# A change to a kernel

A Trainium2 kernel in raw Bass. Each change is traced through the code before it is run; then its result is given, and at the end why.

## The inputs

The reference program's inputs, by name, type and shape:

~~~text
L0_attn_X: float32 [32, 256, 128]
L0_attn_Wq: float32 [128, 1024]
L0_attn_bq: float32 [1024]
L0_attn_Wk: float32 [128, 1024]
L0_attn_Wv: float32 [128, 1024]
L0_attn_Wproj: float32 [1024, 128]
L0_attn_bproj: float32 [128]
L0_attn_Wr: float32 [128, 160]
L0_attn_br: float32 [160]
L0_attn_b_nd: float32 [10, 128]
L0_ffn_router_w: float32 [8, 128]
L0_ffn_w1: float32 [8, 512, 128]
L0_ffn_b1: float32 [8, 512]
L0_ffn_w2: float32 [8, 128, 512]
L0_ffn_b2: float32 [8, 128]
~~~

## The kernel

This version passes the check below. Parts that the changes do not touch are left out, as marked.

~~~python
from contextlib import ExitStack
import concourse.bass as bass
from concourse import mybir
ALU = mybir.AluOpType
ACT = mybir.ActivationFunctionType
AX_X = mybir.AxisListType.X
F32 = mybir.dt.float32
F32R = mybir.dt.float32r
U32 = mybir.dt.uint32
I32 = mybir.dt.int32
P = 128
BANK = 512
NEG = -1.0e9
BIG = 3.0e38
EPS = 1e-5
def at(start, size):
    return slice(start, start + size) if isinstance(start, int) else bass.ds(start, size)
def here(i, h, heads, start):
    return heads if h >= 0 else not isinstance(i, int) or i > start
def wait_from(engine, semaphore, value):
    if not isinstance(value, int) or value > 0:
        engine.wait_ge(semaphore, value)
def wait_apart(engine, semaphore, value, met):
    if isinstance(value, int):
        wait_from(engine, semaphore, value)
    else:
        value = engine.to_reg(value)
        engine.wait_ge(met, 1)
        engine.wait_ge(semaphore, value)
def build(nc, X, Wq, bq, Wk, Wv, Wproj, bproj, Wr, br, b_nd, router_w, w1, b1, w2, b2, out):
    B, T, E = X.shape
    NB, WIN = b_nd.shape
    H = Wr.shape[1] // NB
    DQ = Wq.shape[1] // H
    NX, FF, _ = w1.shape
    TILES = B * T // P
    PAIRS = H // 2
    FC = FF // P
    BLOCKS = B * T // BANK
    PER = BANK // P
    TOP = 2
    PLACES = (TOP * B * T - NX) // BANK + NX
    HALF = B // 2
    GROUPS = H // PER
    RS = 3 * PER * NB
    SCALE = 1.0 / float(DQ) ** 0.5
    QB = 4
    assert E == P and WIN == P and T == 2 * P and 2 * DQ == P and FC == 4 and NX == 8 and H == 16
    ctx = ExitStack()
    with ctx:
        top = [((nc.sbuf_base + 31) // 32) * 32]
        def sb(name, shape, dt=F32):
            size = 4
            for n in shape[1:]:
                size *= n
            t = nc.alloc_sbuf_tensor_at(name, shape, dt, offset=top[0])
            top[0] += (size + 31) // 32 * 32
            return t
        def sem(name):
            return ctx.enter_context(nc.semaphore(name))
        acc = sb("acc", [P, TILES, E])
        xnT = sb("xnT", [P, B * T])
        wm_hi = sb("wm_hi", [P, H, P], F32R)
        wm_lo = sb("wm_lo", [P, H, P], F32R)
        wr_hi = sb("wr_hi", [P, GROUPS * RS], F32R)
        wr_lo = sb("wr_lo", [P, GROUPS * RS], F32R)
        basis = sb("basis", [RS, BANK], F32R)
# ... lines 68 to 151 left out
        val = sb("val", [P, 2, H * DQ])
        br_rep = sb("br_rep", [NB, H, P])
        gst = sb("gst", [P, 2, BANK])
        xg_hi = sb("xg_hi", [P, T], F32R)
        xg_lo = sb("xg_lo", [P, T], F32R)
        xq_hi = sb("xq_hi", [P, 2 * T], F32R)
        xq_lo = sb("xq_lo", [P, 2 * T], F32R)
        r_hi = sb("r_hi", [RS, BANK], F32R)
        rT = sb("rT", [RS, 2, BANK], F32R)
        qry = sb("qry", [P, QB, P])
        qry_hi = sb("qry_hi", [P, QB, P], F32R)
        qry_lo = sb("qry_lo", [P, QB, P], F32R)
# ... lines 164 to 174 left out
        gbias = sb("gbias", [P, H * P])
        assert top[0] - H * P * 4 - PER * TOP * 4 - (TOP + 1) * PER * E * 4 >= experts_end
        assert top[0] <= nc.sbuf_usable_end, top[0]
        ps = ctx.enter_context(nc.psum_tensor("ps", [P, 8, BANK], F32))
        ROW = 2 * P
        skew = nc.dram_tensor("skew", [2 * H * P * ROW], F32)
        xn_d = nc.dram_tensor("xn_d", [B * T, E], F32)
        x_place = nc.dram_tensor("x_place", [PLACES * BANK, E], F32)
        y_place = nc.dram_tensor("y_place", [PLACES * BANK, E], F32)
        w1_d = nc.dram_tensor("w1_d", [NX, P, ROW1], F32)
        w2_d = nc.dram_tensor("w2_d", [NX, P, ROW2], F32)
        def skew_rows(tile, head, count, first, size, pitch):
            return bass.AP(skew, (tile * H + head) * P * ROW + first,
                           [[pitch, P], [P * ROW, count], [1, size]])
# ... lines 189 to 250 left out
        val_made = sem("val_made")
        g_staged = sem("g_staged")
        r_high = sem("r_high")
        r_made = sem("r_made")
        skew_out = [sem(f"skew_out{n}") for n in range(2)]
        skew_in = [sem(f"skew_in{u}") for u in range(2 * GROUPS)]
        q_psum = sem("q_psum")
        q_made = sem("q_made")
        q_low = sem("q_low")
# ... lines 260 to 271 left out
        PREP = [("w2", NX, False), ("small", 5, False), ("wq", 2, False), ("wk", 2, False),
                ("brev", 1, False), ("qbias", 2, False), ("wm", 4, True), ("w1", NX, True)]
        FIRST, SPLITS_BEFORE = {}, []
        n = s = 0
        for name, count, split in PREP:
# ... lines 277 to 281 left out
        PREP_GROUPS, PREP_SPLITS = n, s
        RING = 4
        XT_BANK, LGT_BANK, LG_BANK = (4, 5), 6, 7
        H_BANK, Y_BANK, XB_BANK = (0, 1, 2, 3), (4, 5), (6, 7)
        Q_BANK, S_BANK, PT_BANK, HEAD_BANK, MISC_BANK, OUT_BANK = (0, 1), (2, 3), 4, 5, 6, 7
        UNITS = [(0, "v", 0, 0, 0), (1, "v", 0, 1, 0), (2, "g", 3, 0, 0), (3, "g", 3, 1, 0), (4, "v", 1, 0, 0),
                 (5, "v", 1, 1, 0), (8, "r", 0, 0, 1), (9, "r", 1, 0, 1), (10, "g", 0, 0, 1), (11, "g", 0, 1, 1),
                 (12, "g", 1, 0, 1), (13, "g", 1, 1, 1), (14, "g", 2, 0, 1), (15, "g", 2, 1, 1)]
        START = [("r", k, 0) for k in range(2)] + [("g", g, t) for g in range(GROUPS - 1) for t in range(2)]
        LAG = 6
        LAST_OWN = 6
        G_UNITS = 2 * GROUPS
        def wm_heads(w, k):
            a = 8 * (k // 2)
            return w[:, a:a + 8, :].rearrange("p (n two) e -> p two n e", two=2)[:, k % 2, :, :]
        def bank4(g):
            return ps[:, g % RING, :].rearrange("p (n e) -> p n e", n=4)
# ... lines 299 to 333 left out
            def keep_rows(k, u):
                wait_apart(sp, xn_made, k + 1, w2_in)
                sp.dma_start(xn_v[:, at(PER * k, PER), :], xn[:, u, :, :]).then_inc(xn_out[u], 16)
# ... lines 337 to 350 left out
            def write_unit(k, g, t):
                wait_apart(sp, g_staged, k + 1, filled)
                sp.dma_start(skew_rows(t, PER * g, PER, 0, P, ROW),
                             gst[:, t, :].rearrange("p (h j) -> p h j", h=PER)
                             ).then_inc(skew_out[t], 16)
            def read_unit(i, g, t):
                wait_apart(sp, skew_out[t], (i * GROUPS + g + 1) * 16, filled)
                wait_apart(sp, logit_made, i * H + PER * (g + 1) - H, filled)
                if t == 0:
                    dst, src = extra[:, PER * g:PER * g + PER, 0:P], skew_rows(0, PER * g, PER, P - 1, P, ROW - 1)
                else:
                    dst, src = extra[:, PER * g:PER * g + PER, P:3 * P], skew_rows(1, PER * g, PER, -1, 2 * P, ROW - 1)
                sp.dma_start(dst, src).then_inc(skew_in[2 * g + t], 16)
            def positions(i, groups):
                last = None
                for g in groups:
                    for t in range(2):
                        wait_apart(sp, skew_in[2 * g + t], i * 16, filled)
                        write_unit(i * G_UNITS + 2 * g + t, g, t)
                        if last:
                            read_unit(i, *last)
                        last = (g, t)
                read_unit(i, *last)
            def fetch_rows(i):
                wait_apart(sp, spread, i * (PER * TOP * 16), filled)
                sp.dma_start(xrow[:, :, :], xn_v[:, at(PER * i, PER), :]).then_inc(xrow_in, 16)
            def spread_body(i):
                positions(i, [GROUPS - 1])
                fetch_rows(i)
                positions(i + 1, range(GROUPS - 1))
# ... lines 381 to 389 left out
            def first_weights(b, u, k):
                wait_apart(sp, hid_made, (b - 1) * FC, filled)
                e = sp.value_load(owner[0:1, at(b, 1)], min_val=0, max_val=NX - 1)
                sp.dma_start(w1b[:, u, :].bitcast(F32), w1_d[bass.ds(e, 1), :, :].rearrange("a p c -> p (a c)")
                             ).then_inc(w1b_in[u], 16)
            def second_weights(b, u, k):
                wait_apart(sp, y_made, b - 1, filled)
                e = sp.value_load(owner[0:1, at(b, 1)], min_val=0, max_val=NX - 1)
                sp.dma_start(w2b[:, u, :], w2_d[bass.ds(e, 1), :, :].rearrange("a p c -> p (a c)")
                             ).then_inc(w2b_in[u], 16)
            xp_v = x_place[:, :].rearrange("(u p) e -> p u e", p=P)
            yp_v = y_place[:, :].rearrange("(u p) e -> p u e", p=P)
            def block_rows(b, u, k):
                wait_apart(sp, xb_psum, b - 1, filled)
                sp.dma_start(placed[:, u, :, :], xp_v[:, at(PER * b, PER), :]).then_inc(rows_in[u], 16)
            def block_out(b, u, k):
                wait_apart(sp, y_made, b + 1, filled)
                sp.dma_start(yp_v[:, at(PER * b, PER), :], yrow[:, u, :, :]).then_inc(y_out[u], 16)
            def experts(b, u, k):
                second_weights(b, u, k)
                if not isinstance(b, int) or b + 1 < PLACES:
                    first_weights(b + 1, 1 - u, None)
                if not isinstance(b, int) or b + 2 < PLACES:
                    block_rows(b + 2, u, None)
                if not isinstance(b, int) or b > 0:
                    block_out(b - 1, 1 - u, None)
# ... lines 416 to 429 left out
            def store(n):
                sp.wait_ge(added, TOP * (n + 1))
                wait_apart(sp, attn_added, n + HALF + 1, filled)
                sp.dma_start(out_v[:, at(PER * n, PER), :], acc[:, at(PER * n, PER), :]).then_inc(out_done, 16)
# ... lines 434 to 445 left out
        def _(pool):
# ... lines 447 to 481 left out
            def split(i, hi, lo, made):
                nc.gpsimd.tensor_copy(hi, xnT[:, at(i * T, T)]).then_inc(made, 1)
                wait_apart(pool, made, 2 * i + 1, const_made)
                nc.gpsimd.tensor_tensor(lo, xnT[:, at(i * T, T)], hi.bitcast(F32), ALU.subtract).then_inc(made, 1)
            def split_q(i):
                half = at((i % 2) * T, T)
                split(i, xq_hi[:, half], xq_lo[:, half], xq_made)
            table_x = x_place[:, :]
            table_y = y_place[:, :]
            def move_row(i, n):
                t, k = n // TOP, n % TOP
                index = bass.IndirectOffsetOnAxis(at_now[:, t, k:k + 1], 0)
                if i is FORTH:
                    nc.gpsimd.indirect_dma_start(table_x, index, xrow[:, t, :], None).then_inc(spread, 16)
                else:
                    nc.gpsimd.indirect_dma_start(yget[:, t, k, :], None, table_y, index).then_inc(fetched, 16)
            def sequence(i, way, start, heads=True, more=True):
                for j in range(H if heads else LAG):
                    h = j - 2
                    if here(i, h, heads, start):
                        wait_apart(pool, inv_made, i * H + h + 1, const_made)
                        nc.gpsimd.tensor_scalar(prob[:, h % 4, 0:P], prob[:, h % 4, 0:P], inv[:, h % 4, 0:1], 1.0,
                                                ALU.mult, ALU.mult).then_inc(norm_made, 1)
                        nc.gpsimd.tensor_scalar(prob[:, h % 4, P:], prob[:, h % 4, P:], inv[:, h % 4, 1:2], 1.0,
                                                ALU.mult, ALU.mult).then_inc(norm_made, 1)
                    if j == 2 and more:
                        wait_apart(pool, s_psum, i * H, const_made)
                        split_q(i + 1)
                    if j == 6 and more:
                        wait_apart(pool, misc_psum, len(START) + i * len(UNITS) + LAST_OWN, const_made)
                        split(i + 1, xg_hi[:, :], xg_lo[:, :], xg_made)
                    if j == 8 and heads:
                        if way is FORTH:
                            wait_apart(pool, spread, i * (PER * TOP * 16), const_made)
                            first_tile = i * PER
                        else:
                            wait_apart(pool, added, TOP * (i - HALF), const_made)
                            first_tile = (i - HALF) * PER
                        nc.gpsimd.tensor_copy(at_now[:, :, :], place[:, at(first_tile, PER), :]).then_inc(at_made, 1)
                        if way is FORTH:
                            wait_apart(pool, xrow_in, (i + 1) * 16, const_made)
                        wait_apart(pool, at_made, i + 1, const_made)
                    if j >= 8 and heads:
                        move_row(way, j - 8)
            FORTH, BACK = "forth", "back"
# ... lines 527 to 539 left out
        def _(act):
            def prep_copy(g, dst, src, scale=1.0):
                act.wait_ge(prep_made, g + 1)
                nc.scalar.activation(dst, src, ACT.Copy, scale=scale).then_inc(prep_high, 1)
            def bank(g, parts=P, cols=BANK):
                return ps[0:parts, g % RING, 0:cols]
            g = FIRST["w2"]
# ... lines 547 to 561 left out
            for k in range(4):
                prep_copy(FIRST["wm"] + k, wm_heads(wm_hi, k), bank4(FIRST["wm"] + k), -SCALE)
            act.wait_ge(var_ready, 1)
            nc.scalar.activation(std[:, :], var[:, :], ACT.Sqrt).then_inc(std_ready, 1)
            for k in range(2):
                act.wait_ge(xnT_psum, k + 1)
                nc.scalar.copy(xnT[:, k * BANK:(k + 1) * BANK], ps[:, XT_BANK[k % 2], :]).then_inc(xnT_made, 1)
            with act.Fori(1, BLOCKS // 2) as kk:
                for u in range(2):
                    act.wait_ge(xnT_psum, 2 * kk + (u + 1))
                    nc.scalar.copy(xnT[:, at((2 * kk + u) * BANK, BANK)],
                                   ps[:, XT_BANK[u], :]).then_inc(xnT_made, 1)
            for u in range(2):
                act.wait_ge(xn_out[u], BLOCKS // 2 * 16)
            for e in range(NX):
                prep_copy(FIRST["w1"] + e, w1s[:, e, 0:FF], bank(FIRST["w1"] + e))
            act.wait_ge(route, 1)
            nc.scalar.activation(ex[:, :], m2[:, :], ACT.Exp).then_inc(route_exp, 1)
            for k in range(GROUPS):
                act.wait_ge(gb_psum, k + 1)
                nc.scalar.copy(gbias[:, k * BANK:(k + 1) * BANK], ps[:, k % 4, :]).then_inc(gb_made, 1)
            def values(count, half, tile):
                act.wait_ge(misc_psum, count + 1)
                nc.scalar.copy(val[:, tile, half * BANK:(half + 1) * BANK], ps[:, MISC_BANK, :]).then_inc(val_made, 1)
            def queries(i, h):
                act.wait_ge(q_psum, i * H + h + 1)
                wait_from(act, s_psum, i * H + h - QB + 1)
                for a, dst in enumerate((qry, qry_hi)):
                    ins = nc.scalar.activation(dst[:, h % QB, :], ps[:, Q_BANK[h % 2], a * P:(a + 1) * P],
                                               ACT.Identity, bias=qbias[:, h % 2, h // 2:h // 2 + 1])
                ins.then_inc(q_made, 1)
            def weights(count, before):
                act.wait_ge(misc_psum, count + 1)
                wait_from(act, r_made, before)
                nc.scalar.copy(r_hi[:, :], ps[0:RS, MISC_BANK, :]).then_inc(r_high, 1)
            def sequence(i, start, heads=True, more=True):
                for j in range(H if heads else LAG):
                    if heads and (j + 1 < H or more):
                        queries(i if j + 1 < H else i + 1, (j + 1) % H)
                    for n, (slot, kind, half, tile, ahead) in enumerate(UNITS):
                        if slot == j and kind == "v" and heads and (more or not ahead):
                            wait_from(act, head_psum, (i + ahead - 1) * PAIRS + (half + 1) * PAIRS // 2)
                            values(len(START) + i * len(UNITS) + n, half, tile)
                        if slot == j and kind == "r" and heads and more:
                            weights(len(START) + i * len(UNITS) + n, (i + 1) * 2 + half)
                    h = j - 1
                    if here(i, h, heads, start):
                        act.wait_ge(logit_made, i * H + h + 1)
                        wait_from(act, pT_psum, i * H + h - 3)
                        for t, (a, b) in enumerate(((0, P), (P, 3 * P))):
                            nc.scalar.activation(prob[:, h % 4, a:b], logit[:, h % 2, a:b], ACT.Exp, scale=-1.0,
                                                 bias=low[:, h % 2, t:t + 1],
                                                 accum_out=total[:, h % 4, t:t + 1]).then_inc(prob_made, 1)
                    h = j - 4
                    if here(i, h, heads, start) and h % 2:
                        pair = h // 2
                        act.wait_ge(head_psum, i * PAIRS + (pair + 1))
                        wait_from(act, out_psum, i * PAIRS + (pair - 1))
                        nc.scalar.copy(headT[:, pair % 2, :], ps[:, HEAD_BANK, 0:T]).then_inc(head_made, 1)
            def experts(b, u, k):
                if not isinstance(b, int) or b + 1 < PLACES:
                    high_part(b + 1, 1 - u)
                for c in range(FC):
                    if c == 0:
                        wait_from(act, y_psum, b - 1)
                        act.wait_ge(w1b_in[u], 16 * k + 16)
                    act.wait_ge(hid_psum, b * FC + c + 1)
                    nc.scalar.activation(hid[:, u, c, :], ps[:, H_BANK[c], :], ACT.Gelu,
                                         bias=w1b[:, u, 2 * FF + c:2 * FF + c + 1].bitcast(F32)).then_inc(hid_made, 1)
            def high_part(b, u):
                act.wait_ge(xb_psum, b + 1)
                wait_from(act, hid_psum, (b - 1) * FC)
                nc.scalar.copy(xb_hi[:, u, :], ps[:, XB_BANK[u], :]).then_inc(xb_high, 1)
            for s0 in (0, HALF):
                s1 = s0 + HALF
                for k in range(2):
                    weights(s0 * len(UNITS) + k, s0 * 2 + k)
                queries(s0, 0)
                sequence(s0, s0)
                with act.Fori(s0 + 1, s1 - 1) as i:
                    sequence(i, s0)
                sequence(s1 - 1, s0, more=False)
# ... lines 644 to 654 left out
        def _(dve):
            chain = [0]
            def link(ins):
                chain[0] += 1
                ins.then_inc(route_chain, 1)
                dve.wait_ge(route_chain, chain[0])
            GRP = 8
            for q in range(4):
                dve.wait_ge(x_in[q], 16)
                with dve.Fori(2 * q, 2 * q + 2) as s:
                    for n in range(GRP):
                        ins = nc.vector.bn_stats(stats[:, at(GRP * s + n, 1), :].rearrange("p a b -> p (a b)"),
                                                 acc[:, at(GRP * s + n, 1), :].rearrange("p a b -> p (a b)"))
                    ins.then_inc(stats_made, 1)
            dve.wait_ge(stats_made, TILES // GRP)
            mean_e, dev_e, mean_o, dev_o = (stats[:, :, n] for n in (1, 2, 4, 5))
# ... lines 671 to 676 left out
            link(nc.vector.scalar_tensor_tensor(out=var[:, :], in0=var[:, :], scalar=1.0 / E, in1=std[:, :],
                                                op0=ALU.mult, op1=ALU.add))
            nc.vector.tensor_scalar(var[:, :], var[:, :], EPS, None, ALU.add).then_inc(var_ready, 1)
            def low_part(g, dst, hi, src, scale):
                dve.wait_ge(prep_high, g + 1)
                nc.vector.scalar_tensor_tensor(out=dst, in0=src, scalar=scale, in1=hi, op0=ALU.mult,
                                               op1=ALU.subtract).then_inc(prep_low, 1)
# ... lines 684 to 701 left out
            def norm_block(k, u, half):
                wait_from(dve, xnT_psum, k - 1)
                wait_from(dve, xn_out[u], half * 16)
                for n in range(PER):
                    ins = nc.vector.tensor_scalar(
                        xn[:, u, n, :], acc[:, at(PER * k + n, 1), :].rearrange("p a b -> p (a b)"),
                        mean[:, at(PER * k + n, 1)], rstd[:, at(PER * k + n, 1)],
                        ALU.subtract, ALU.mult)
                ins.then_inc(xn_made, 1)
            def logits_T(k):
                dve.wait_ge(lgT_psum, k + 1)
                wait_from(dve, lg_psum, k)
                nc.vector.tensor_copy(lgT[:, :], ps[0:NX, LGT_BANK, :]).then_inc(lgT_made, 1)
            def logits(k):
                dve.wait_ge(lg_psum, k + 1)
                nc.vector.tensor_copy(lg[:, at(PER * k, PER), :],
                                      ps[:, LG_BANK, 0:PER * NX].rearrange("p (t e) -> p t e", t=PER)
                                      ).then_inc(lg_made, 1)
# ... lines 720 to 739 left out
            def over(v):
                return v[:, :].unsqueeze(2).broadcast_to(wide)
# ... lines 742 to 798 left out
            dve.wait_ge(bproj_added, BLOCKS)
            nc.vector.tensor_tensor(wtop[:, :, 1], ex[:, :], wtop[:, :, 0], ALU.mult).then_inc(route, 1)
            dve.wait_ge(route, 2)
            dve.wait_ge(w_stored, 32)
            nc.vector.tensor_copy(br_rep[:, :, :], brT[:, :].unsqueeze(2).broadcast_to([NB, H, P])).then_inc(rep_made, 1)
            def positions(count, i, g, t):
                dve.wait_ge(misc_psum, count + 1)
                wait_from(dve, skew_out[t], (i * GROUPS + g) * 16)
                nc.vector.tensor_tensor(gst[:, t, :], ps[:, MISC_BANK, :], gbias[:, g * BANK:(g + 1) * BANK],
                                        ALU.add).then_inc(g_staged, 1)
            def queries(i, h):
                dve.wait_ge(q_made, i * H + h + 1)
                nc.vector.scalar_tensor_tensor(out=qry_lo[:, h % QB, :], in0=ps[:, Q_BANK[h % 2], P:T],
                                               scalar=qbias[:, h % 2, h // 2:h // 2 + 1],
                                               in1=qry_hi[:, h % QB, :].bitcast(F32),
                                               op0=ALU.add, op1=ALU.subtract).then_inc(q_low, 1)
            def weights(count, before, k):
                dve.wait_ge(misc_psum, count + 1)
                dve.wait_ge(r_high, before + 1)
                nc.vector.scalar_tensor_tensor(out=rT[:, k, :], in0=r_hi[:, :].bitcast(F32), scalar=minus_low[0:RS, :],
                                               in1=ps[0:RS, MISC_BANK, :], op0=ALU.mult, op1=ALU.add
                                               ).then_inc(r_made, 1)
            dve.wait_ge(gb_made, GROUPS)
            dve.wait_ge(mask_made, 2)
            def sequence(i, start, heads=True, more=True):
                for j in range(H if heads else LAG):
                    for n, (slot, kind, g, t, ahead) in enumerate(UNITS):
                        if slot == j and kind == "g" and heads and (more or not ahead):
                            positions(len(START) + i * len(UNITS) + n, i + ahead, g, t)
                        if slot == j and kind == "r" and heads and more:
                            weights(len(START) + i * len(UNITS) + n, (i + 1) * 2 + g, g)
                    h = j - 2
                    if here(i, h, heads, start):
                        dve.wait_ge(prob_made, 2 * (i * H + h + 1))
                        wait_from(dve, norm_made, 2 * (i * H + h - 3))
                        nc.vector.reciprocal(inv[:, h % 4, :], total[:, h % 4, :]).then_inc(inv_made, 1)
                    h = j - 1
                    if here(i, h, heads, start):
                        wait_apart(dve, s_psum, i * H + h + 1, const_made)
                        wait_apart(dve, prob_made, 2 * (i * H + h - 1), const_made)
                        if h >= 0 and h % PER == 0:
                            wait_apart(dve, skew_in[2 * (h // PER)], (i + 1) * 16, const_made)
                            dve.wait_ge(skew_in[2 * (h // PER) + 1], (i + 1) * 16)
                        for t, (a, b) in enumerate(((0, P), (P, 3 * P))):
                            ins = nc.vector.tensor_tensor_reduce(
                                out=logit[:, h % 2, a:b], in0=ps[:, S_BANK[h % 2], a:b], in1=extra[:, h % H, a:b],
                                scale=1.0, scalar=BIG, op0=ALU.add, op1=ALU.min, accum_out=low[:, h % 2, t:t + 1])
                        ins.then_inc(logit_made, 1)
                    if heads and (j + 1 < H or more):
                        queries(i if j + 1 < H else i + 1, (j + 1) % H)
                    h = j - 3
                    if here(i, h, heads, start):
                        dve.wait_ge(pT_psum, i * H + h + 1)
                        wait_from(dve, head_psum, i * PAIRS + (h // 2 - 1))
                        nc.vector.tensor_copy(probT[:, h % 4, :], ps[:, PT_BANK, 0:3 * P]).then_inc(pT_made, 1)
                    if j == LAG - 1 and here(i, -1, heads, start):
                        dve.wait_ge(out_psum, i * PAIRS)
                        x = acc[:, at(2 * (i - 1), 2), :]
                        nc.vector.tensor_tensor(x, ps[:, OUT_BANK, 0:2 * E].rearrange("p (t e) -> p t e", t=2), x,
                                                ALU.add).then_inc(attn_added, 1)
                    if j in (LAG, LAG + 2) and start == HALF and here(i, -1, heads, start):
                        add_rows(i - HALF - 1, (j - LAG) // 2)
            def add_rows(n, k):
                if k == 0:
                    wait_from(dve, fetched, (n + 1) * (PER * TOP * 16))
                    dve.wait_ge(attn_added, n + HALF + 1)
                else:
                    dve.wait_ge(added, TOP * n + 1)
                for t in range(PER):
                    x = acc[:, at(PER * n + t, 1), :].rearrange("p a b -> p (a b)")
                    ins = nc.vector.scalar_tensor_tensor(out=x, in0=yget[:, t, k, :],
                                                         scalar=wtop[:, at(PER * n + t, 1), k], in1=x,
                                                         op0=ALU.mult, op1=ALU.add)
                ins.then_inc(added, 1)
            def low_x(b, u):
                dve.wait_ge(xb_high, b + 1)
                wait_from(dve, hid_psum, (b - 1) * FC)
                nc.vector.tensor_tensor(xb_lo[:, u, :], ps[:, XB_BANK[u], :], xb_hi[:, u, :].bitcast(F32),
                                        ALU.subtract).then_inc(xb_low, 1)
            def block_y(b, u, k):
                dve.wait_ge(y_psum, b + 1)
                wait_from(dve, y_out[u], k * 16)
                nc.vector.tensor_tensor(yrow[:, u, :, :], ps[:, Y_BANK[u], :].rearrange("p (t e) -> p t e", t=PER),
                                        w2b[:, u, FF:ROW2].unsqueeze(1).broadcast_to([P, PER, E]),
                                        ALU.add).then_inc(y_made, 1)
            def experts(b, u, k):
                if not isinstance(b, int) or b + 1 < PLACES:
                    low_x(b + 1, 1 - u)
                if not isinstance(b, int) or b > 0:
                    block_y(b - 1, 1 - u, k if u == 1 else k - 1)
            for s0 in (0, HALF):
                s1 = s0 + HALF
                for n, (kind, g, t) in enumerate(START):
                    if kind == "g":
                        positions(s0 * len(UNITS) + n, s0, g, t)
                    else:
                        weights(s0 * len(UNITS) + n, s0 * 2 + g, g)
                queries(s0, 0)
                sequence(s0, s0)
                with dve.Fori(s0 + 1, s1 - 1) as i:
                    sequence(i, s0)
                sequence(s1 - 1, s0, more=False)
# ... lines 901 to 914 left out
        def _(pe):
            def room(g):
                if g >= RING:
                    pe.wait_ge(prep_high, g - RING + 1)
                    done = SPLITS_BEFORE[g - RING + 1]
                    if done:
                        pe.wait_ge(prep_low, done)
                return g % RING
            pe.wait_ge(const_made, 4)
            pe.wait_ge(w2_in, 16)
            for e in range(NX):
                b = room(FIRST["w2"] + e)
                for c in range(FC):
                    mm = nc.tensor.transpose(ps[:, b, c * P:(c + 1) * P], stage[:, FC * e + c, :], ident[:, :])
                mm.then_inc(prep_made, 1)
            pe.wait_ge(small_in, 112)
            for k, (src, rows, cols) in enumerate(((rw_r, NX, E), (b_r, NB, WIN), (b1_r, NX * FC, P), (bq_r, PAIRS, P),
                                                   (br_r, H, NB))):
                b = room(FIRST["small"] + k)
                nc.tensor.transpose(ps[0:cols, b, 0:rows], src[:, :], ident[0:rows, 0:rows]).then_inc(prep_made, 1)
            pe.wait_ge(attn_in, 80)
            for w, src in (("wq", wq_r), ("wk", wk_r)):
# ... lines 937 to 961 left out
            def turn(k, u):
                pe.wait_ge(xn_made, k + 1)
                wait_from(pe, xnT_made, k - 1)
                for n in range(PER):
                    mm = nc.tensor.transpose(ps[:, XT_BANK[u], n * P:(n + 1) * P], xn[:, u, n, :], ident[:, :])
                mm.then_inc(xnT_psum, 1)
            def router(k):
                pe.wait_ge(xnT_made, k + 1)
                wait_from(pe, lgT_made, k)
                nc.tensor.matmul(ps[0:NX, LGT_BANK, :], rwT[:, :], xnT[:, at(k * BANK, BANK)],
                                 start=True, stop=True).then_inc(lgT_psum, 1)
            def router_back(k):
                wait_apart(pe, lgT_made, k + 1, const_made)
                wait_apart(pe, lg_made, k, const_made)
                for n in range(PER):
                    mm = nc.tensor.transpose(ps[:, LG_BANK, n * NX:(n + 1) * NX], lgT[:, n * P:(n + 1) * P],
                                             ident[0:NX, 0:NX])
                mm.then_inc(lg_psum, 1)
# ... lines 980 to 983 left out
            def router_pair(kk):
                for u in range(2):
                    router_back(2 * kk + (u - 2))
                    turn(2 * kk + u, u)
                    router(2 * kk + (u - 1))
# ... lines 989 to 1002 left out
            def product(dst, parts, start=True, stop=True):
                (a_hi, a_lo), (b_hi, b_lo) = parts
                nc.tensor.matmul(dst, a_hi, b_hi, start=start, stop=False)
                nc.tensor.matmul(dst, a_hi, b_lo, start=False, stop=False)
                return nc.tensor.matmul(dst, a_lo, b_hi, start=False, stop=stop)
# ... lines 1008 to 1012 left out
            def turn_x(b, u, k):
                pe.wait_ge(rows_in[u], 16 * k + 16)
                wait_from(pe, xb_low, b - 1)
                for t in range(PER):
                    mm = nc.tensor.transpose(ps[:, XB_BANK[u], t * P:(t + 1) * P], placed[:, u, t, :], ident[:, :])
                mm.then_inc(xb_psum, 1)
            def expert_in(b, u, k):
                pe.wait_ge(w1b_in[u], 16 * k + 16)
                pe.wait_ge(xb_low, b + 1)
                for c in range(FC):
                    wait_from(pe, hid_made, (b - 1) * FC + c + 1)
                    f = slice(c * P, (c + 1) * P)
                    product(ps[:, H_BANK[c], :], ((w1b[:, u, f], w1b[:, u, FF + c * P:FF + (c + 1) * P]),
                                                  (xb_hi[:, u, :], xb_lo[:, u, :]))).then_inc(hid_psum, 1)
            def expert_out(b, u, k):
                pe.wait_ge(hid_made, (b + 1) * FC)
                pe.wait_ge(w2b_in[u], 16 * k + 16)
                wait_from(pe, y_made, b - 1)
                for t in range(PER):
                    for c in range(FC):
                        mm = nc.tensor.matmul(ps[:, Y_BANK[u], t * P:(t + 1) * P], hid[:, u, c, t * P:(t + 1) * P],
                                              w2b[:, u, c * P:(c + 1) * P], start=(c == 0), stop=(c == FC - 1))
                mm.then_inc(y_psum, 1)
            def experts(b, u, k):
                if not isinstance(b, int) or b + 1 < PLACES:
                    turn_x(b + 1, 1 - u, k + 1 if u == 1 else k)
                expert_in(b, u, k)
                if not isinstance(b, int) or b > 0:
                    expert_out(b - 1, 1 - u, k if u == 1 else k - 1)
            pe.wait_ge(rep_made, 1)
            for k in range(GROUPS):
                for n in range(PER):
                    mm = nc.tensor.matmul(ps[:, k % 4, n * P:(n + 1) * P], br_rep[:, PER * k + n, :], brev[:, :],
                                          start=True, stop=True)
                mm.then_inc(gb_psum, 1)
            pe.wait_ge(gb_made, GROUPS)
            pe.wait_ge(wv_split, 2)
            pe.wait_ge(wr_split, 2)
            pe.wait_ge(basis_in, 3 * PER * 16)
            def unit(kind, n, tile, seq, values, weights, positions):
                wait_from(pe, val_made, values)
                wait_from(pe, r_made, weights)
                wait_from(pe, g_staged, positions)
                if kind == "v":
                    rows, cols = slice(tile * P, (tile + 1) * P), slice(n * BANK, (n + 1) * BANK)
                    mm = product(ps[:, MISC_BANK, :], ((xg_hi[:, rows], xg_lo[:, rows]),
                                                       (wv_hi[:, cols], wv_lo[:, cols])))
                elif kind == "r":
                    for k in range(2):
                        cols = slice((2 * n + k) * RS, (2 * n + k + 1) * RS)
                        mm = product(ps[0:RS, MISC_BANK, k * T:(k + 1) * T], ((wr_hi[:, cols], wr_lo[:, cols]),
                                                                              (xg_hi[:, :], xg_lo[:, :])))
                else:
                    a = n % 2 * T + tile * P
                    mm = nc.tensor.matmul(ps[:, MISC_BANK, :], rT[:, n // 2, a:a + P], basis[:, :],
                                          start=True, stop=True)
                mm.then_inc(misc_psum, 1)
            def queries(i, h):
                wait_from(pe, q_made, i * H + h - 1)
                wait_from(pe, q_low, i * H + h - 1)
                x = at((i % 2) * T, T)
                product(ps[:, Q_BANK[h % 2], 0:T], ((wm_hi[:, h, :], wm_lo[:, h, :]),
                                                    (xq_hi[:, x], xq_lo[:, x]))).then_inc(q_psum, 1)
            def sequence(i, start, heads=True, more=True):
                n_v, n_r, n_g = 0, 2, len(START) - 2
                for j in range(H if heads else LAG):
                    if heads and (j + 1 < H or more):
                        if j + 1 == H:
                            pe.wait_ge(xq_made, 2 * i + 4)
                        queries(i if j + 1 < H else i + 1, (j + 1) % H)
                    for n, (slot, kind, k, t, ahead) in enumerate(UNITS):
                        if slot == j and heads and (more or not ahead):
                            if n == LAST_OWN:
                                pe.wait_ge(xg_made, 2 * i + 4)
                            unit(kind, k, t, i + ahead, i * 4 + n_v, i * 2 + n_r, i * G_UNITS + n_g)
                            n_v, n_r, n_g = n_v + (kind == "v"), n_r + (kind == "r"), n_g + (kind == "g")
                    h = j - 1
                    if here(i, h, heads, start):
                        pe.wait_ge(q_low, i * H + h + 1)
                        wait_from(pe, logit_made, i * H + h - 1)
                        x0 = i * T if h >= 0 else (i - 1) * T
# ... lines 1094 to 1096 left out
                        product(ps[:, S_BANK[h % 2], P:3 * P], ((qry_hi[:, h % QB, :], qry_lo[:, h % QB, :]),
                                                                (xq_hi[:, x], xq_lo[:, x]))).then_inc(s_psum, 1)
                    h = j - 3
                    if here(i, h, heads, start):
                        pe.wait_ge(norm_made, 2 * (i * H + h + 1))
                        wait_from(pe, pT_made, i * H + h)
                        for n in range(3):
                            mm = nc.tensor.transpose(ps[:, PT_BANK, n * P:(n + 1) * P],
                                                     prob[:, h % 4, n * P:(n + 1) * P], ident[:, :])
                        mm.then_inc(pT_psum, 1)
                    h = j - 4
                    if here(i, h, heads, start) and h % 2:
                        pair = h // 2
                        if pair == 0:
                            pe.wait_ge(val_made, 4 * i + 2)
                        if pair == PAIRS // 2:
                            pe.wait_ge(val_made, 4 * i + 4)
                        pe.wait_ge(pT_made, i * H + h + 1)
                        wait_from(pe, head_made, i * PAIRS + pair)
                        for s in range(2):
                            q = slice(0, T) if s == 0 else slice(P, T)
                            p = slice(0, T) if s == 0 else slice(T, 3 * P)
                            for n in range(2):
                                hh = h - 1 + n
                                v = hh % H * DQ
                                mm = nc.tensor.matmul(ps[DQ * n:DQ * n + DQ, HEAD_BANK, q],
                                                      val[:, s, v:v + DQ], probT[:, hh % 4, p],
                                                      start=(s == 0), stop=(s == 1), skip_group_check=True)
                        mm.then_inc(head_psum, 1)
                    h = j - 5
                    if here(i, h, heads, start) and h % 2:
                        pair = h // 2
                        pe.wait_ge(head_made, i * PAIRS + (pair + 1))
                        if pair == 0:
                            wait_from(pe, attn_added, i)
                        for t in range(2):
                            mm = nc.tensor.matmul(ps[:, OUT_BANK, t * E:(t + 1) * E],
                                                  headT[:, pair % 2, t * P:(t + 1) * P], wproj[:, pair % PAIRS, :],
                                                  start=(pair == 0 and t == 0), stop=(pair == -1),
                                                  skip_group_check=True)
                        mm.then_inc(out_psum, 1)
            for s0 in (0, HALF):
                s1 = s0 + HALF
                pe.wait_ge(xg_made, 2 * s0 + 2)
                for n, (kind, k, t) in enumerate(START):
                    unit(kind, k, t, s0, s0 * 4, s0 * 2 + min(n, 2), s0 * G_UNITS + max(n - 2, 0))
                pe.wait_ge(xq_made, 2 * s0 + 2)
                queries(s0, 0)
                sequence(s0, s0)
# ... lines 1146 to 1159 left out
_INS = ['L0_attn_X', 'L0_attn_Wq', 'L0_attn_bq', 'L0_attn_Wk', 'L0_attn_Wv', 'L0_attn_Wproj', 'L0_attn_bproj',
        'L0_attn_Wr', 'L0_attn_br', 'L0_attn_b_nd', 'L0_ffn_router_w', 'L0_ffn_w1', 'L0_ffn_b1', 'L0_ffn_w2', 'L0_ffn_b2']
_OUTS = [((32, 256, 128), 'float32')]
def kernel(**inputs):
# ... lines 1164 to 1169 left out
    for name in _INS:
        a = _np.ascontiguousarray(inputs[name])
        arrays[f"in_{name}_dram"] = a
        args.append(nc.dram_tensor(f"in_{name}_dram", a.shape, _mybir.dt.from_np(a.dtype), kind="ExternalInput").ap())
    for i, (shape, dtype) in enumerate(_OUTS):
        dt = _mybir.dt.from_np(_np.dtype(dtype))
        args.append(nc.dram_tensor(f"out_{i}_dram", shape, dt, kind="ExternalOutput").ap())
# ... lines 1177 to 1181 left out
~~~

## The check

Each version is built for the chip and then run in the instruction-level simulator with its race detector on. The run must end, and the outputs must be finite and agree with the reference within bounds. A version can fail by a data race, a semaphore race, a deadlock, NaN or inf, wrong values, a read of memory that it has not written, or a refusal by the build. The simulator fills memory that was never written with NaN and refuses most reads of bytes that still belong to an earlier tile.

## Change 1, to the kernel above

~~~diff
--- before.py
+++ after.py
@@ -283,7 +283,7 @@
         RING = 4
         XT_BANK, LGT_BANK, LG_BANK = (4, 5), 6, 7
         H_BANK, Y_BANK, XB_BANK = (0, 1, 2, 3), (4, 5), (6, 7)
-        Q_BANK, S_BANK, PT_BANK, HEAD_BANK, MISC_BANK, OUT_BANK = (0, 1), (2, 3), 4, 5, 6, 7
+        Q_BANK, S_BANK, PT_BANK, HEAD_BANK, MISC_BANK, OUT_BANK = 0, (2, 3), 4, 5, (1, 6), 7
         UNITS = [(0, "v", 0, 0, 0), (1, "v", 0, 1, 0), (2, "g", 3, 0, 0), (3, "g", 3, 1, 0), (4, "v", 1, 0, 0),
                  (5, "v", 1, 1, 0), (8, "r", 0, 0, 1), (9, "r", 1, 0, 1), (10, "g", 0, 0, 1), (11, "g", 0, 1, 1),
                  (12, "g", 1, 0, 1), (13, "g", 1, 1, 1), (14, "g", 2, 0, 1), (15, "g", 2, 1, 1)]
@@ -580,20 +580,20 @@
             for k in range(GROUPS):
                 act.wait_ge(gb_psum, k + 1)
                 nc.scalar.copy(gbias[:, k * BANK:(k + 1) * BANK], ps[:, k % 4, :]).then_inc(gb_made, 1)
-            def values(count, half, tile):
+            def values(count, u, half, tile):
                 act.wait_ge(misc_psum, count + 1)
-                nc.scalar.copy(val[:, tile, half * BANK:(half + 1) * BANK], ps[:, MISC_BANK, :]).then_inc(val_made, 1)
+                nc.scalar.copy(val[:, tile, half * BANK:(half + 1) * BANK], ps[:, MISC_BANK[u], :]).then_inc(val_made, 1)
             def queries(i, h):
                 act.wait_ge(q_psum, i * H + h + 1)
                 wait_from(act, s_psum, i * H + h - QB + 1)
                 for a, dst in enumerate((qry, qry_hi)):
-                    ins = nc.scalar.activation(dst[:, h % QB, :], ps[:, Q_BANK[h % 2], a * P:(a + 1) * P],
+                    ins = nc.scalar.activation(dst[:, h % QB, :], ps[:, Q_BANK, h % 2 * T + a * P:h % 2 * T + (a + 1) * P],
                                                ACT.Identity, bias=qbias[:, h % 2, h // 2:h // 2 + 1])
                 ins.then_inc(q_made, 1)
-            def weights(count, before):
+            def weights(count, u, before):
                 act.wait_ge(misc_psum, count + 1)
                 wait_from(act, r_made, before)
-                nc.scalar.copy(r_hi[:, :], ps[0:RS, MISC_BANK, :]).then_inc(r_high, 1)
+                nc.scalar.copy(r_hi[:, :], ps[0:RS, MISC_BANK[u], :]).then_inc(r_high, 1)
             def sequence(i, start, heads=True, more=True):
                 for j in range(H if heads else LAG):
                     if heads and (j + 1 < H or more):
@@ -601,9 +601,9 @@
                     for n, (slot, kind, half, tile, ahead) in enumerate(UNITS):
                         if slot == j and kind == "v" and heads and (more or not ahead):
                             wait_from(act, head_psum, (i + ahead - 1) * PAIRS + (half + 1) * PAIRS // 2)
-                            values(len(START) + i * len(UNITS) + n, half, tile)
+                            values(len(START) + i * len(UNITS) + n, n % 2, half, tile)
                         if slot == j and kind == "r" and heads and more:
-                            weights(len(START) + i * len(UNITS) + n, (i + 1) * 2 + half)
+                            weights(len(START) + i * len(UNITS) + n, n % 2, (i + 1) * 2 + half)
                     h = j - 1
                     if here(i, h, heads, start):
                         act.wait_ge(logit_made, i * H + h + 1)
@@ -635,7 +635,7 @@
             for s0 in (0, HALF):
                 s1 = s0 + HALF
                 for k in range(2):
-                    weights(s0 * len(UNITS) + k, s0 * 2 + k)
+                    weights(s0 * len(UNITS) + k, k % 2, s0 * 2 + k)
                 queries(s0, 0)
                 sequence(s0, s0)
                 with act.Fori(s0 + 1, s1 - 1) as i:
@@ -801,32 +801,27 @@
             dve.wait_ge(route, 2)
             dve.wait_ge(w_stored, 32)
             nc.vector.tensor_copy(br_rep[:, :, :], brT[:, :].unsqueeze(2).broadcast_to([NB, H, P])).then_inc(rep_made, 1)
-            def positions(count, i, g, t):
+            def positions(count, u, i, g, t):
                 dve.wait_ge(misc_psum, count + 1)
                 wait_from(dve, skew_out[t], (i * GROUPS + g) * 16)
-                nc.vector.tensor_tensor(gst[:, t, :], ps[:, MISC_BANK, :], gbias[:, g * BANK:(g + 1) * BANK],
+                nc.vector.tensor_tensor(gst[:, t, :], ps[:, MISC_BANK[u], :], gbias[:, g * BANK:(g + 1) * BANK],
                                         ALU.add).then_inc(g_staged, 1)
             def queries(i, h):
                 dve.wait_ge(q_made, i * H + h + 1)
-                nc.vector.scalar_tensor_tensor(out=qry_lo[:, h % QB, :], in0=ps[:, Q_BANK[h % 2], P:T],
+                nc.vector.scalar_tensor_tensor(out=qry_lo[:, h % QB, :], in0=ps[:, Q_BANK, h % 2 * T + P:(h % 2 + 1) * T],
                                                scalar=qbias[:, h % 2, h // 2:h // 2 + 1],
                                                in1=qry_hi[:, h % QB, :].bitcast(F32),
                                                op0=ALU.add, op1=ALU.subtract).then_inc(q_low, 1)
-            def weights(count, before, k):
+            def weights(count, u, before, k):
                 dve.wait_ge(misc_psum, count + 1)
                 dve.wait_ge(r_high, before + 1)
                 nc.vector.scalar_tensor_tensor(out=rT[:, k, :], in0=r_hi[:, :].bitcast(F32), scalar=minus_low[0:RS, :],
-                                               in1=ps[0:RS, MISC_BANK, :], op0=ALU.mult, op1=ALU.add
+                                               in1=ps[0:RS, MISC_BANK[u], :], op0=ALU.mult, op1=ALU.add
                                                ).then_inc(r_made, 1)
             dve.wait_ge(gb_made, GROUPS)
             dve.wait_ge(mask_made, 2)
             def sequence(i, start, heads=True, more=True):
                 for j in range(H if heads else LAG):
-                    for n, (slot, kind, g, t, ahead) in enumerate(UNITS):
-                        if slot == j and kind == "g" and heads and (more or not ahead):
-                            positions(len(START) + i * len(UNITS) + n, i + ahead, g, t)
-                        if slot == j and kind == "r" and heads and more:
-                            weights(len(START) + i * len(UNITS) + n, (i + 1) * 2 + g, g)
                     h = j - 2
                     if here(i, h, heads, start):
                         dve.wait_ge(prob_made, 2 * (i * H + h + 1))
@@ -846,6 +841,11 @@
                         ins.then_inc(logit_made, 1)
                     if heads and (j + 1 < H or more):
                         queries(i if j + 1 < H else i + 1, (j + 1) % H)
+                    for n, (slot, kind, g, t, ahead) in enumerate(UNITS):
+                        if slot == j and kind == "g" and heads and (more or not ahead):
+                            positions(len(START) + i * len(UNITS) + n, n % 2, i + ahead, g, t)
+                        if slot == j and kind == "r" and heads and more:
+                            weights(len(START) + i * len(UNITS) + n, n % 2, (i + 1) * 2 + g, g)
                     h = j - 3
                     if here(i, h, heads, start):
                         dve.wait_ge(pT_psum, i * H + h + 1)
@@ -890,9 +890,9 @@
                 s1 = s0 + HALF
                 for n, (kind, g, t) in enumerate(START):
                     if kind == "g":
-                        positions(s0 * len(UNITS) + n, s0, g, t)
+                        positions(s0 * len(UNITS) + n, n % 2, s0, g, t)
                     else:
-                        weights(s0 * len(UNITS) + n, s0 * 2 + g, g)
+                        weights(s0 * len(UNITS) + n, n % 2, s0 * 2 + g, g)
                 queries(s0, 0)
                 sequence(s0, s0)
                 with dve.Fori(s0 + 1, s1 - 1) as i:
@@ -1049,32 +1049,32 @@
             pe.wait_ge(wv_split, 2)
             pe.wait_ge(wr_split, 2)
             pe.wait_ge(basis_in, 3 * PER * 16)
-            def unit(kind, n, tile, seq, values, weights, positions):
+            def unit(u, kind, n, tile, seq, values, weights, positions):
                 wait_from(pe, val_made, values)
                 wait_from(pe, r_made, weights)
                 wait_from(pe, g_staged, positions)
                 if kind == "v":
                     rows, cols = slice(tile * P, (tile + 1) * P), slice(n * BANK, (n + 1) * BANK)
-                    mm = product(ps[:, MISC_BANK, :], ((xg_hi[:, rows], xg_lo[:, rows]),
+                    mm = product(ps[:, MISC_BANK[u], :], ((xg_hi[:, rows], xg_lo[:, rows]),
                                                        (wv_hi[:, cols], wv_lo[:, cols])))
                 elif kind == "r":
                     for k in range(2):
                         cols = slice((2 * n + k) * RS, (2 * n + k + 1) * RS)
-                        mm = product(ps[0:RS, MISC_BANK, k * T:(k + 1) * T], ((wr_hi[:, cols], wr_lo[:, cols]),
+                        mm = product(ps[0:RS, MISC_BANK[u], k * T:(k + 1) * T], ((wr_hi[:, cols], wr_lo[:, cols]),
                                                                               (xg_hi[:, :], xg_lo[:, :])))
                 else:
+                    pe.wait_ge(r_made, 2 * seq + n // 2 + 1)
                     a = n % 2 * T + tile * P
-                    mm = nc.tensor.matmul(ps[:, MISC_BANK, :], rT[:, n // 2, a:a + P], basis[:, :],
+                    mm = nc.tensor.matmul(ps[:, MISC_BANK[u], :], rT[:, n // 2, a:a + P], basis[:, :],
                                           start=True, stop=True)
                 mm.then_inc(misc_psum, 1)
             def queries(i, h):
                 wait_from(pe, q_made, i * H + h - 1)
                 wait_from(pe, q_low, i * H + h - 1)
                 x = at((i % 2) * T, T)
-                product(ps[:, Q_BANK[h % 2], 0:T], ((wm_hi[:, h, :], wm_lo[:, h, :]),
+                product(ps[:, Q_BANK, h % 2 * T:(h % 2 + 1) * T], ((wm_hi[:, h, :], wm_lo[:, h, :]),
                                                     (xq_hi[:, x], xq_lo[:, x]))).then_inc(q_psum, 1)
             def sequence(i, start, heads=True, more=True):
-                n_v, n_r, n_g = 0, 2, len(START) - 2
                 for j in range(H if heads else LAG):
                     if heads and (j + 1 < H or more):
                         if j + 1 == H:
@@ -1084,8 +1084,9 @@
                         if slot == j and heads and (more or not ahead):
                             if n == LAST_OWN:
                                 pe.wait_ge(xg_made, 2 * i + 4)
-                            unit(kind, k, t, i + ahead, i * 4 + n_v, i * 2 + n_r, i * G_UNITS + n_g)
-                            n_v, n_r, n_g = n_v + (kind == "v"), n_r + (kind == "r"), n_g + (kind == "g")
+                            done = [x[1] for x in UNITS[:max(n - 1, 0)]]
+                            unit(n % 2, kind, k, t, i + ahead, i * 4 + done.count("v"), i * 2 + 2 + done.count("r"),
+                                 i * G_UNITS + len(START) - 2 + done.count("g") - (n == 0))
                     h = j - 1
                     if here(i, h, heads, start):
                         pe.wait_ge(q_low, i * H + h + 1)
@@ -1139,7 +1140,8 @@
                 s1 = s0 + HALF
                 pe.wait_ge(xg_made, 2 * s0 + 2)
                 for n, (kind, k, t) in enumerate(START):
-                    unit(kind, k, t, s0, s0 * 4, s0 * 2 + min(n, 2), s0 * G_UNITS + max(n - 2, 0))
+                    done = [x[0] for x in START[:max(n - 1, 0)]]
+                    unit(n % 2, kind, k, t, s0, s0 * 4, s0 * 2 + done.count("r"), s0 * G_UNITS + done.count("g"))
                 pe.wait_ge(xq_made, 2 * s0 + 2)
                 queries(s0, 0)
                 sequence(s0, s0)
~~~

### Trace

1. Hunks in order.
- Constants: `Q_BANK` becomes the single bank 0; `MISC_BANK` becomes (1, 6).
- ACT `values`, `weights`: read `MISC_BANK[u]`. ACT `queries`: reads bank 0 columns `h % 2 * T + a * P` onward.
- ACT `sequence` and start loop: pass `n % 2` or `k % 2`.
- DVE `positions`, `weights`: read `MISC_BANK[u]`. DVE `queries`: reads bank 0 columns `h % 2 * T + P` to `(h % 2 + 1) * T`.
- DVE `sequence`: the UNITS loop moves behind `queries`. Start loop passes `n % 2`.
- PE `unit`: writes `MISC_BANK[u]`; "g" gains `pe.wait_ge(r_made, 2 * seq + n // 2 + 1)`.
- PE `queries`: writes bank 0 columns `h % 2 * T:(h % 2 + 1) * T`; waits unchanged.
- PE `sequence` and start loop: the `r_made`, `g_staged` counts come from `done`, the units up to n-2; in `sequence` the `val_made` count does too.

2. Shapes. T = 256, BANK = 512. Even heads take columns 0:256 of bank 0, odd heads 256:512. Each PE output is 256 fp32 inside one bank. ACT reads 0:128 and 128:256 for even h, 256:384 and 384:512 for odd h. DVE reads 128:256 or 384:512. All are in range, and every PSUM reader is ACT or DVE, each with one PSUM tensor input.

3. Bank parity across engines. `len(START)` = 2 + 3·2 = 8 and `len(UNITS)` = 14. PE, ACT and DVE all index by the position n in the same list, so writer and reader name the same bank. START ends at n=7 (bank 6), UNITS begins at n=0 (bank 1) and ends at n=13 (bank 6). The alternation is unbroken.

4. START counts, s0 = 0. Does unit n wait for the readers of unit n-2?
- n=0 (r, bank 1) and n=1 (r, bank 6): `done` is empty, no wait.
- n=2 (g, bank 1): `done` = [r], `r_made` ≥ 1. DVE `weights` of n=0 follows `r_high`, so both readers of bank 1 have finished.
- n=3: `r_made` ≥ 2. n=4: `g_staged` ≥ 1, the reader of n=2. n=7: `g_staged` ≥ 4, the reader of n=5.
- The new wait for g=0,1 is `r_made` ≥ 1 and for g=2 is ≥ 2, which covers `rT[:, 0]` and `rT[:, 1]`.
- `r_hi` reuse: ACT `weights` k=1 has `wait_from(act, r_made, 1)`, unchanged.
These counts match.

5. UNITS counts, sequence i.
- n=0: `g_staged` ≥ 8i+6−1. For i=0 that is 5, the reader of START n=6 (fifth g, bank 1). For i=1 it is 13; the total after sequence 0 is 6+8 = 14, so 13 is unit n=12, bank 1.
- n=1: `g_staged` ≥ 8i+6, unit n=13 or START n=7, bank 6.
- n=2: `val_made` ≥ 4i+1 (unit 0). n=4: `g_staged` ≥ 8i+7 (unit 2). n=6: `val_made` ≥ 4i+3 (unit 4). n=7: 4i+4. n=8: `r_made` ≥ 2i+3 (unit 6). n=13: `g_staged` ≥ 8i+6+2+4 counts units 2, 3, 8, 9, 10, 11, which ends at unit 11, bank 6.
- New wait: n=2 has g=3, seq=i, `r_made` ≥ 2i+2, already met. n=8 has seq=i+1, g=0, ≥ 2i+3. n=12 has g=2, ≥ 2i+4.
- Overwrite of `rT[:, 0]` by DVE at n=6 follows `misc_psum` of that unit, and its PE readers are earlier matmuls, which complete in program order.
- Last trip, i=15 with `more=False`: units 0 to 5 only, `g_staged` ends at 8·15+8 = 128. START at s0=16, n=0 waits `val_made` ≥ 64, `r_made` ≥ 32, `g_staged` ≥ 128. All are reached.
The MISC double buffer is ordered.

6. First use of banks 0 and 1. The `gb_psum` matmuls fill banks 0 to 3, and `pe.wait_ge(gb_made, GROUPS)` precedes the first unit. The step between the two halves lies in left-out lines of `kernel` and is not judged.

7. The moved DVE loop: can it deadlock? At slot j, DVE runs the reciprocal, the logits of h=j−1 (needs `s_psum`), `queries(j+1)`, then the unit. PE at slot j runs `queries(j+1)`, the unit, then the scores of j−1. The PE unit at slot j waits only for readers of unit n−2, which sit in earlier slots. With the new `r_made` wait, slot 10 needs DVE `weights` of slot 8, and slot 14 that of slot 9. `extra` for g=3 needs `positions` at slots 2 and 3 and is awaited at h=12. Groups 0 to 2 of sequence i+1 are staged at slots 10 to 15, before h=0 of i+1. ACT `weights` at slot 8 needs only `misc_psum` and an earlier `r_made`. No cycle forms.

8. Bank 0 shared by two heads. The PE waits are `wait_from(pe, q_made, i * H + h - 1)` and the same on `q_low`. `q_made` counts one per head, so value iH+h−1 means head h−2 has been read. That suited two banks. Is head h−1 still being read while head h is written into the same bank?
- `queries(0, 0)`: both values are −1, no wait. The third matmul increments `q_psum` to 1.
- ACT passes `act.wait_ge(q_psum, 1)` and reads `ps[:, 0, 0:128]` and `ps[:, 0, 128:256]`. DVE then passes `q_made` ≥ 1 and reads `ps[:, 0, 128:256]`.
- PE goes straight into `sequence(0, 0)`, j=0, `queries(0, 1)`. Both values are 0 and `wait_from` skips them. Three matmuls write `ps[:, 0, 256:512]` on all 128 partitions.
No wait lies between these PE writes and the ACT reads released by the preceding matmul. The columns are disjoint, but the Trainium skill, "PSUM — Partial Sum Buffer", states that two engines on one bank and quadrant collide even at disjoint columns, and that guarding must be by bank. All four quadrants are touched by both sides.

9. Middle and last trips. For i=5, h=7, PE waits for 86, meaning global heads 0 to 85 are read, and writes head 87. Head 86 is in the other half of bank 0 and may still be under ACT or DVE read. The scores just before it in PE order wait `q_low` only for h = j−2, an older head. A second pair also appears: ACT `queries(h+1)` waits on `q_psum` and on `s_psum` for head h−3, not on `q_low` of head h, so its read of bank 0 is unordered with DVE's read of head h. The same page counts read against read as a collision. The pattern holds through i=31.

10. Written-bits. `start=True` for head h+1 clears the bits of all of bank 0, but head h's three matmuls were issued earlier and PE matmuls finish in order. The data stay, so values are not altered by this.

11. Weighing. The MISC counts, the `rT` wait, the written-bits and the DVE reorder all close. The one fault is the unordered access to bank 0, present by construction from the second query product on, before any output is formed. The addresses do not overlap, so the remaining doubt is whether the detector tracks PSUM by bank; the check lists a bank conflict as a race. The forecast is a data race on bank 0 between PE `queries(0, 1)` and ACT `queries(0, 0)`.

Verdict before the run: it fails with a data race (chance of passing: 17 in 100).

### Result

The version failed with a data race.

~~~text
PsumBankConflict: PSUM bank conflict (core 0): Activation READ(ps) and the earlier PE WRITE(ps) both use PSUM bank 0, partitions 0-31, and nothing orders them: the earlier instruction is PE instruction #304 and engine Activation is only synchronized with PE instructions through #301.
Prior Instruction I-6463 :  PE Matmult out=[dt.float32@ps_set+256:[[4096, 128], [1, 256]]] in=[dt.float32r@xq_hi_137_set:[[512, 128], [1, 256]], dt.float32r@wm_lo_52_set+128:[[2048, 128], [1, 128]]] start_tensor_calc=False stop_tensor_calc=True tile_size=(128, 128) tile_position=(0, 0)  update:S[q_psum]++1
Current Instruction I-1936 : ACT Activation wait:S[q_psum]>=1 out=[dt.float32@qry_141_set:[[512, 128], [1, 128]]] in=[dt.float32@ps_set:[[4096, 128], [1, 128]], dt.float32@qbias_60_set:[[16, 128], [1, 1]], 1, 0] func=ActivationFunctionType.Identity 
~~~

## Trying a fix

Steps 8 and 9 hold. PE #304 writes `ps_set+256` from `wm_lo` at 128, head 1's last product; Activation, synchronized through #301, reads head 0's half for `qry`. A repair can make PE `queries` await both readers of head h-1, which also orders Activation's read against DVE's.

~~~diff
--- before.py
+++ after.py
@@ -1070,6 +1070,6 @@
                 mm.then_inc(misc_psum, 1)
             def queries(i, h):
-                wait_from(pe, q_made, i * H + h - 1)
-                wait_from(pe, q_low, i * H + h - 1)
+                wait_from(pe, q_made, i * H + h)
+                wait_from(pe, q_low, i * H + h)
                 x = at((i % 2) * T, T)
                 product(ps[:, Q_BANK, h % 2 * T:(h % 2 + 1) * T], ((wm_hi[:, h, :], wm_lo[:, h, :]),
~~~

Waiting for `i * H + h` puts both reads of head h-1 before the next write in bank 0, and through `q_psum` before the next ACT read. The risk is a cycle: PE at slot j now needs DVE `queries` of slot j-1, which needs scores that PE issued in slot j-1, so none forms. Both counts reach 256 before the second half. Likely safe left-out transitions and the unproven use of banks 1 and 6 remain. Chance of passing: 88 in 100.

The patched version passed the check.

The run confirms the patched waits and reaches the end without a cycle; it was not run on a chip. The patch cures the fault: each query product follows all three reads of the head before it, two by ACT and one by DVE. The `q_made` half is redundant, since DVE's `q_low` follows `q_made`. Given up is the overlap of writing head h with reading head h−1; banks 1 and 6 still alternate.

## Why change 1 failed

The rule is that two engines on one PSUM bank and quadrant must be ordered, even at disjoint columns. The Trainium skill, "PSUM — Partial Sum Buffer", states it, and the detector applies it.

Before the change, `Q_BANK[h % 2]` made head h−2 the previous user of the bank, so a wait for `i * H + h - 1` was enough.

On a chip, overlapping accesses raise `PSUM_COLLISION` (status 1004) and readers mostly get wrong data, per that page; not run.

The trace in hindsight. Step 8 decided it and named the reported pair. The counts of steps 4, 5 and 9 recount correctly.

Step 7 is false at "waits only for readers of unit n−2": at `n == LAST_OWN` (6) PE also waits for `xg_made` ≥ 2i+4. Pool's `split` behind it needs `misc_psum` through unit 5, so no cycle forms.

The message settles the doubt of step 11: the detector tracks bank and quadrant. Step 11 is false at "the check lists a bank conflict as a race": the printed check names a data race and does not mention banks. The ACT/DVE pair of step 9 was not reported in the failing run. The patched version orders it too, because PE waits for `q_low` of head h before the `q_psum` increment that releases ACT to head h+1. Step 6 left the passage between the halves unjudged, as those lines are left out; they stand before `def kernel`, so they are not in `kernel` as the step says.

To carry over. When two PSUM buffers that had a bank each are packed into halves of one bank, recount the writer's and both readers' waits per bank. A wait for the user two steps back leaves the other half's reader unordered.
